# A change to a kernel

A Trainium2 kernel in raw Bass. Each change is traced through the code before it is run; then its result is given, and at the end why.

## The inputs

From the reference program:

~~~python
kernel_name = 'mk_conv_attn_hybrid_d2_conv_nchw128_r4_a0959e'
~~~

The reference program's inputs, by name, type and shape:

~~~text
x: float32 [32, 32, 16, 25]
L0_conv_A_learned: float32 [25, 25]
L0_conv_A_flat: float32 [25, 25]
L0_conv_A_intra: float32 [25, 25]
L0_conv_A_inter: float32 [25, 25]
L0_conv_Wgc: float32 [32, 32]
L0_conv_bn_gc: float32 [4, 32]
L0_conv_Wb1: float32 [8, 32]
L0_conv_bn_b1: float32 [4, 8]
L0_conv_Wt1: float32 [8, 8, 5]
L0_conv_bn_t1: float32 [4, 8]
L0_conv_Wb2: float32 [8, 32]
L0_conv_bn_b2: float32 [4, 8]
L0_conv_Wt2: float32 [8, 8, 5]
L0_conv_bn_t2: float32 [4, 8]
L0_conv_Wb3: float32 [8, 32]
L0_conv_bn_b3: float32 [4, 8]
L0_conv_bn_p3: float32 [4, 8]
L0_conv_Wb4: float32 [8, 32]
L0_conv_bn_b4: float32 [4, 8]
L1_attn_rotation_params: float32 [1024]
L1_attn_entangle_params: float32 [1024]
L1_attn_Wq: float32 [32, 32]
L1_attn_Wk: float32 [32, 32]
L1_attn_Wv: float32 [32, 32]
L1_ffn_W: float32 [32, 32]
L1_ffn_V: float32 [32, 32]
L1_ffn_gamma: float32 [32]
L1_ffn_beta: float32 [32]
~~~

## The kernel

This version passes the check below. Parts that the changes do not touch are left out, as marked.

~~~python
from contextlib import ExitStack
import numpy as np
import concourse.bass as bass
from concourse import mybir
F32 = mybir.dt.float32
BF16 = mybir.dt.bfloat16
I32 = mybir.dt.int32
ALU = mybir.AluOpType
ACT = mybir.ActivationFunctionType
B, C, T, V = 32, 32, 16, 25
N = T * V
NB = 4
G = B // NB
PAIRS = G // 2
P = NB * C
BR, CB, K = 4, C // 4, 5
CH = C // 2
TT, MT = 4, 100
OUTER = (-2, -1, 1, 2)
PAD = 4 * V
BN_EPS = LN_EPS = 1e-5
L = 10
NC = N // L
UNROLL = 5
# ... lines 25 to 33 stand in the diff
    for name, width in entries:
# ... lines 35 to 46 stand in the diff
        def sb(name, shape, dt=F32):
            return ctx.enter_context(nc.sbuf_tensor(name, shape, dt))
        def sem(name):
            return ctx.enter_context(nc.semaphore(name))
        cst = sb("cst", [P, ALL_W])
        def c_(name, rows=P):
# ... lines 53 to 62 stand in the diff
        wsc = sb("wsc", [P, P])
        diag = sb("diag", [P, P])
        flag = sb("flag", [1, 1], I32)
        ps = ctx.enter_context(nc.psum_tensor("ps", [P, 8, 512], F32))
        sq = [sb(f"sq{h}", [P, N])[:, :] for h in range(2)]
# ... lines 68 to 77 stand in the diff
            cut[0] += width
            return a if dt == F32 else a.bitcast(dt)
        xks = piece(2 * TT * P).rearrange("p (g n) -> p g n", g=2)
        xk = [xks[:, h, :] for h in range(2)]
        y0 = [piece(N) for _ in range(2)]
        y4 = [piece(N) for _ in range(2)]
# ... lines 84 to 91 stand in the diff
                  for _ in range(2))
        rk = [piece(N) for _ in range(2)]
        rq = [piece(N) for _ in range(2)]
# ... lines 95 to 117 stand in the diff
        def col(n, w=1, rows=P):
            return small[0:rows, n:n + w]
        rowsum, dmax, dln, dcol = (col(n, 1, MT) for n in range(4))
        bn_ln, bn_r, bn_s, bn_ms, bn_h = (col(4 + 3 * n, 3) for n in range(5))
        bn_s2, bn_h2 = col(19, 3), col(22, 3)
        mv, mm, tot, m2, vv, lnv, rsv, scl, msc, shf, okc = (
# ... lines 124 to 131 stand in the diff
        zeroed, abs_done, dve_c, act_c, pe_c, prep_done = (
            sem(n) for n in ("zeroed", "abs_done", "dve_c", "act_c", "pe_c", "prep_done"))
        (v_mixed, y0_ready, mixed, y_ready, branched, zp_ready, mx_ready, u_ready, u_act, pooled, tapped, ts_ready,
         t0_ready) = (
# ... lines 136 to 145 stand in the diff
                             "pv_done", "rden_ready", "nrm_ready", "t1_ready"))
        centered2, sq2_ready, var2_done, ln2_ready, rs2_ready, xl2_ready, wx_done, stat_ready = (
            sem(n) for n in ("centered2", "sq2_ready", "var2_done", "ln2_ready", "rs2_ready", "xl2_ready",
                             "wx_done", "stat_ready"))
        bn_c, bn_pe, bn_act, wsc_ready, start_ok, cmp_c, cmp_pe, flag_ok, added = (
            sem(n) for n in ("bn_c", "bn_pe", "bn_act", "wsc_ready", "start_ok", "cmp_c", "cmp_pe", "flag_ok",
                             "added"))
        pre = [sem("pre0"), sem("pre1")]
        y_ok = [sem("y_ok0"), sem("y_ok1")]
        CREDIT = 2
        CREDIT1 = 1
        CREDIT_DMA = 16
# ... lines 158 to 163 stand in the diff
            return tap_in[par][j][C * k:C * k + C, :], zp[par][C * j:C * j + C, o:o + N]
        def at(t, g):
            return t[:, bass.ds(g, 1), :].rearrange("p o n -> p (o n)")
        block = ctx.enter_context(nc.Block())
        @block.sync
        def _(sp):
# ... lines 170 to 179 stand in the diff
                    kpp, qpp = kp[par], qp[par]
                    for scratch, lo, hi, part in (
                            (dka, 0, 2, kpp[:, 0:1].to_broadcast([P, 2, N])),
                            (dka, 2, 4, kpp[:, 1:2].to_broadcast([P, 2, N])),
                            (dqa, 0, 2, qpp[:, 1:3]), (dqa, 2, 4, qpp[:, 1:3]),
                            (dkb, 0, 2, kpp[:, 0:3:2]),
                            (dqb, 0, 2, qpp[:, 0:2])):
                        sp.dma_start(scratch[bass.ds(g, 1), :, N * lo:N * hi].rearrange("o p (s n) -> (o p) s n", n=N),
# ... lines 188 to 221 stand in the diff
                    sp.dma_start(out[g:g + OUT_G].rearrange("g p n -> p g n"),
                                 outs[:, g:g + OUT_G, :]).then_inc(out_done, 16)
                sp.wait_ge(out_done, 16 * (G // OUT_G) * sums)
            store_output(1)
            sp.wait_ge(flag_ok, 1)
            with sp.If(sp.value_load(flag[0:1, 0:1], min_val=0, max_val=1) != 0):
                store_output(2)
# ... lines 229 to 235 stand in the diff
                nc.gpsimd.memset(t, v).then_inc(zeroed, 1)
            pool.wait_ge(zeroed, len(fills))
            pool.wait_ge(early_in, 16)
            with pool.Fori(0, PAIRS) as i:
                a, b, f = (ep[:, s, :] for s in range(3))
                pool.wait_ge(es_ready, 2 * i + 2 + CREDIT)
                pool.wait_ge(e_stored, 16 * i + CREDIT_DMA)
                nc.gpsimd.tensor_tensor(a, es, c_("not_first").to_broadcast([P, N]), ALU.mult).then_inc(e_step, 1)
                pool.wait_ge(e_step, 3 * i + 1)
                nc.gpsimd.tensor_tensor(es, es, a, ALU.add).then_inc(e_step, 1)
                pool.wait_ge(e_step, 3 * i + 2)
                nc.gpsimd.tensor_tensor(b, es, c_("third").to_broadcast([P, N]), ALU.mult).then_inc(e_step, 1)
                pool.wait_ge(e_step, 3 * i + 3)
                nc.gpsimd.tensor_tensor(f, es, b, ALU.add).then_inc(e_ready, 1)
            def values(g, par):
                nc.gpsimd.tensor_copy(vb[:, par, :], at(vst, g)).then_inc(vb_ready, 1)
            def residual(g):
# ... lines 253 to 258 stand in the diff
                for par in range(2):
                    residual(2 * i + par)
                    values(2 * i + 2 + par, par)
            residual(G - 2)
        @block.scalar
        def _(act):
            act.dma_start(cst[:, 0:LATE_W], consts[:, 0:LATE_W]).then_inc(late_in, 16)
            nc.scalar.preload_act_table_set("natural_log_exp_and_others")
            act.wait_ge(early_in, 16)
            nc.scalar.activation(dd, c_("al", MT), ACT.Abs, accum_out=rowsum)
            nc.scalar.activation(t2, c_("alT", MT), ACT.Abs).then_inc(abs_done, 1)
            nc.scalar.activation(bn_ln, c_("bn_v"), ACT.Ln, bias=c_("eps")).then_inc(act_c, 1)
            act.wait_ge(act_c, 1)
            nc.scalar.activation(bn_r, bn_ln, ACT.Exp, scale=-0.5).then_inc(act_c, 1)
# ... lines 273 to 275 left out
            nc.scalar.activation(dcol, dln, ACT.Exp, scale=-0.5).then_inc(act_c, 1)
# ... lines 277 to 282 left out
            def branches(i):
                for par in range(2):
                    act.wait_ge(branched, 2 * i + par + 1)
                    for lo, hi, f in ((0, 96, ACT.Relu), (96, P, ACT.Identity)):
                        last = nc.scalar.activation(zp[par][lo:hi, PAD:PAD + N], ps[lo:hi, 2 * par, 0:N], f,
                                                    bias=bn_h2[lo:hi, S_Z:S_Z + 1], scale=bn_s2[lo:hi, S_Z:S_Z + 1])
                    last.then_inc(zp_ready, 1)
                for par in range(2):
                    act.wait_ge(zp_ready, 2 * i + par + 1)
                    for k in ACT_TAPS:
                        last = nc.scalar.copy(*tap_input(par, 1, k))
# ... lines 294 to 300 left out
            def squares(i):
# ... lines 302 to 304 left out
            def inverse_roots(i):
                for par in range(2):
                    act.wait_ge(var_done, 2 * i + par + 1)
                    nc.scalar.activation(rstd[par], ps[:, 5 + 2 * par, 0:N], ACT.Ln,
                                         bias=c_("eps")).then_inc(ln_ready, 1)
                for par in range(2):
                    act.wait_ge(ln_ready, 2 * i + par + 1)
                    nc.scalar.activation(rstd[par], rstd[par], ACT.Exp, scale=-0.5).then_inc(rstd_ready, 1)
            def kq_firsts(i):
                for par in range(2):
                    g = 2 * i + par
                    act.wait_ge(kq_done, g + 1)
                    act.wait_ge(kq_stored[par], 96 * i + CREDIT_DMA)
                    for parts, slot, s, n, ready in ((kp, K_AT[0], sqk, 4, k1_ready), (qp, Q_AT[0], sqq, 5, q1_ready)):
                        nc.scalar.copy(parts[par][:, slot, :], ps[:, n + 2 * par, 0:N])
                        nc.scalar.activation(s[par], ps[:, n + 2 * par, 0:N], ACT.Square).then_inc(ready, 1)
            def v_and_squares(i):
# ... lines 322 to 328 stand in the diff
                    nc.scalar.copy(es[lo:hi], ps[lo:hi, 5 + 2 * par, 0:N]).then_inc(es_ready, 1)
            y_relu(0)
            branches(0)
            t_relu(0)
            with act.Fori(0, PAIRS - 1) as i:
                squares(i)
                y_relu(i + 1)
                inverse_roots(i)
                branches(i + 1)
                kq_firsts(i)
# ... lines 339 to 351 stand in the diff
                    act.wait_ge(centered2, g + 1)
                    nc.scalar.activation(sq2, ps[:, 6, 0:N], ACT.Square).then_inc(sq2_ready, 1)
                elif step == 1:
                    act.wait_ge(var2_done, g + 1)
                    nc.scalar.activation(rs2, ps[:, 7, 0:N], ACT.Ln, bias=c_("eps")).then_inc(ln2_ready, 1)
                else:
                    act.wait_ge(ln2_ready, g + 1)
                    nc.scalar.activation(rs2, rs2, ACT.Exp, scale=-0.5).then_inc(rs2_ready, 1)
            def weights(g, par):
# ... lines 361 to 380 stand in the diff
                    if u:
                        outer(0, 0, u - 1)
            weights(1, 1)
# ... lines 384 to 390 stand in the diff
            for step in range(3):
                norm2(G - 1, step)
            act.wait_ge(bn_c, 4)
            nc.scalar.activation(lnv, vv, ACT.Ln, bias=c_("eps")).then_inc(bn_act, 1)
            act.wait_ge(bn_act, 1)
            nc.scalar.activation(rsv, lnv, ACT.Exp, scale=-0.5).then_inc(bn_act, 1)
# ... lines 397 to 399 left out
            def steps(base, count):
                with act.Fori(0, count // UNROLL) as i:
                    for k, bank in enumerate(BANKS):
                        s = UNROLL * i + k
                        for h in range(2):
                            act.wait_ge(pre[h], base + s + 1)
                            nc.scalar.activation(
                                yb[:, bass.ds(s + 1, 1), 4 * h:4 * h + 4, :].rearrange("p o g c -> p (o g c)"),
                                ps[:, 4 * h + bank, 0:HALF], ACT.Sigmoid, bias=shf).then_inc(y_ok[h], 1)
# ... lines 409 to 415 left out
        def _(dve):
# ... lines 417 to 421 left out
            dve.wait_ge(early_in, 16)
# ... lines 423 to 433 left out
            link(nc.vector.scalar_tensor_tensor(out=ia, in0=ps[0:MT, 2, 0:MT], scalar=dcol,
                                                in1=c_("ident", MT)[:, 0:MT], op0=ALU.mult, op1=ALU.add))
            dve.wait_ge(pe_c, 3)
            nc.vector.tensor_copy(mlo[:, 0, :], ps[0:MT, 2, 0:MT])
            link(nc.vector.tensor_copy(t2, ps[0:MT, 3, 0:MT]))
            dve.wait_ge(pe_c, 6)
# ... lines 440 to 446 stand in the diff
                    nc.vector.tensor_copy(y0[par], ps[:, 2 * par, 0:N]).then_inc(y0_ready, 1)
            def tap_inputs(i):
                for par in range(2):
# ... lines 450 to 454 left out
                    for j in range(2):
                        for k in range(len(OUTER)):
                            if j == 0 or k not in ACT_TAPS:
                                last = nc.vector.tensor_copy(*tap_input(par, j, k))
                        last.then_inc(u_ready, 1)
# ... lines 460 to 462 left out
            def add_x(i):
                for par in range(2):
                    dve.wait_ge(tapped, 2 * i + par + 1)
                    nc.vector.scalar_tensor_tensor(out=ts[par], in0=ps[:, 2 * par + 1, 0:N],
                                                   scalar=bn_s2[:, S_POST:S_POST + 1], in1=at(t0, 2 * i + par),
                                                   op0=ALU.mult, op1=ALU.add).then_inc(ts_ready, 1)
            def norm(i):
                for par in range(2):
                    g = 2 * i + par
                    dve.wait_ge(rstd_ready, g + 1)
                    nc.vector.tensor_tensor(xl[par], ps[:, 4 + 2 * par, 0:N], rstd[par],
                                            ALU.mult).then_inc(xl_ready, 1)
            def rests(i):
                for par in range(2):
# ... lines 477 to 481 left out
                    nc.vector.tensor_tensor(rq[par], ps[:, 5 + 2 * par, 0:N], qp[par][:, Q_AT[0], :],
                                            ALU.subtract).then_inc(rq_ready, 1)
            def parts(i):
                for par in range(2):
                    g = 2 * i + par
                    for n, (r, p, slots) in enumerate(((rk, kp, K_AT), (rq, qp, Q_AT))):
                        dve.wait_ge((rk_ready, rq_ready)[n], g + 1)
                        nc.vector.tensor_copy(p[par][:, slots[1], :], r[par]).then_inc(seconds, 1)
                    for n, (r, p, slots) in enumerate(((rk, kp, K_AT), (rq, qp, Q_AT))):
# ... lines 491 to 496 stand in the diff
            add_x(0)
            with dve.Fori(0, PAIRS - 1) as i:
                y_copy(i + 1)
                norm(i)
                tap_inputs(i + 1)
# ... lines 502 to 525 stand in the diff
            def quotient(g, first=False):
                dve.wait_ge(pv_done, g + 1)
                dve.wait_ge(rden_ready, g + 1)
                if not first:
                    dve.wait_ge(t1_ready, g)
# ... lines 531 to 537 stand in the diff
                dve.wait_ge(wx_done, g + 1)
                nc.vector.bn_stats(at(stat, g), ps[:, 7, 0:N]).then_inc(stat_ready, 1)
# ... lines 540 to 547 stand in the diff
                        reciprocals(g - 1, first=not norms)
                    if products and u == 4:
                        quotient(g - 1, first=not norms)
                    if norms and u == 3:
                        norm2(g - 2)
            dve.wait_ge(e_done, G)
            attend(0, 0, False, False)
            attend(1, 1, True, False)
# ... lines 556 to 563 stand in the diff
            nc.vector.tensor_tensor(t0[:, G - 1, :], t0[:, G - 1, :], nrm, ALU.add).then_inc(t1_ready, 1)
            norm2(G - 1)
# ... lines 566 to 577 left out
            nc.vector.tensor_tensor(m2, tot[:, 0:1], tot[:, 0:1], ALU.mult).then_inc(cmp_c, 1)
# ... lines 579 to 581 left out
            blink(nc.vector.tensor_tensor(scl, rsv, c_("gamma"), ALU.mult))
            blink(nc.vector.tensor_scalar(diag[:, :], c_("ident"), scl, None, ALU.mult))
            blink(nc.vector.tensor_tensor(msc, tot[:, 0:1], scl, ALU.mult))
            blink(nc.vector.tensor_tensor(shf, c_("beta"), msc, ALU.subtract))
            nc.vector.memset(yb[:, 0, :, :], 0.0).then_inc(start_ok, 1)
# ... lines 587 to 596 left out
            def add_residual():
                with dve.Fori(0, L // UNROLL) as i:
                    for k in range(UNROLL):
                        j = UNROLL * i + k
                        for h in range(2):
                            dve.wait_ge(y_ok[h], L + j + 1 + CREDIT)
                        nc.vector.tensor_tensor(by_step(outs, j), by_step(t0, j),
                                                yb[:, bass.ds(j + 1, 1), :, :].rearrange("p o g c -> p (o g c)"),
                                                ALU.add).then_inc(added, 1)
            add_residual()
            dve.wait_ge(cmp_c, 3)
            nc.vector.tensor_tensor(yd, yb[:, L, :, :], ys, ALU.subtract).then_inc(cmp_c, 1)
            dve.wait_ge(cmp_c, 4)
            nc.vector.tensor_tensor(ys, yd, yd, ALU.mult).then_inc(cmp_c, 1)
            dve.wait_ge(cmp_c, 5)
            nc.vector.tensor_scalar(yd, ys, MEET, None, ALU.is_le, ALU.add, accum_out=okc).then_inc(cmp_c, 1)
# ... lines 613 to 616 left out
            with dve.If(dve.value_load(flag[0:1, 0:1], min_val=0, max_val=1) != 0):
                with dve.Fori(0, NC - 1) as k:
                    chain(2 * L + L * k)
                for h in range(2):
                    dve.wait_ge(y_ok[h], 2 * L + L * (NC - 1) + CREDIT)
                dve.wait_ge(out_done, 16 * (G // OUT_G))
                add_residual()
# ... lines 624 to 630 stand in the diff
            pe.wait_ge(dve_c, 2)
            mm_(ps[0:MT, 2, 0:MT], t2, dd, start=True, stop=True).then_inc(pe_c, 1)
            pe.wait_ge(dve_c, 9)
            mm_(ps[0:MT, 2, 0:MT], c_("intraT", MT), ia, start=True, stop=True).then_inc(pe_c, 1)
            mm_(ps[0:MT, 3, 0:MT], c_("interT", MT), ia, start=True, stop=True).then_inc(pe_c, 1)
            pe.wait_ge(dve_c, 10)
            mm_(ps[0:MT, 0, 0:MT], c_("flatT", MT), t2, start=True, stop=True).then_inc(pe_c, 1)
            pe.wait_ge(late_in, 16)
            mm_(ps[:, 6, 0:P], c_("rotT"), c_("wqT"), start=True, stop=True).then_inc(pe_c, 1)
            mm_(ps[:, 7, 0:P], c_("entT"), c_("wkT"), start=True, stop=True).then_inc(pe_c, 1)
            pe.wait_ge(prep_done, 1)
            def mix_v(i):
                pe.wait_ge(x_tok_in, 16 * i + 16)
                for par in range(2):
                    if not isinstance(i, int):
                        pe.wait_ge(zp_ready, 2 * i + par - 1)
                    for tt in range(TT):
                        for h in range(2):
                            o = P * tt + NB * CH * h
                            last = mm_(ps[NB * CH * h:NB * CH * (h + 1), 2 * par, MT * tt:MT * tt + MT],
                                       xk[par][0:MT, o:o + NB * CH], mlo[:, h, :], start=True, stop=True,
                                       skip_group_check=True)
                    last.then_inc(v_mixed, 1)
            def mix_c(i):
                for par in range(2):
# ... lines 656 to 658 left out
                    mm_(ps[:, 2 * par + 1, 0:N], c_("mix"), y0[par], start=True, stop=True).then_inc(mixed, 1)
            def branches(i):
                for par in range(2):
                    pe.wait_ge(y_ready, 2 * i + par + 1)
                    mm_(ps[:, 2 * par, 0:N], c_("branch"), y4[par], start=True, stop=True).then_inc(branched, 1)
            def taps(i):
                for par in range(2):
# ... lines 666 to 673 left out
                    mm_(ps[:, 2 * par + 1, 0:N], c_("middle"), zp[par][:, PAD:PAD + N],
                        start=False, stop=True).then_inc(tapped, 1)
            def center(i):
                for par in range(2):
# ... lines 678 to 683 stand in the diff
                    g = 2 * i + par
                    pe.wait_ge(sq_ready, g + 1)
                    pe.wait_ge(es_ready, g + 1)
                    mm_(ps[:, 5 + 2 * par, 0:N], c_("mean"), sq[par], start=True, stop=True).then_inc(var_done, 1)
            def project_kq(i):
                for par in range(2):
                    pe.wait_ge(xl_ready, 2 * i + par + 1)
                    mm_(ps[:, 4 + 2 * par, 0:N], aq[:, 1, :], xl[par], start=True, stop=True)
                    mm_(ps[:, 5 + 2 * par, 0:N], aq[:, 0, :], xl[par], start=True, stop=True).then_inc(kq_done, 1)
            def project_v(i):
# ... lines 694 to 702 stand in the diff
                        o = 2 * C * par + C * n
                        last = mm_(ps[o:o + C, 5 + 2 * par, 0:N], c_("sel"), s[par], start=True, stop=True,
                                   skip_group_check=True)
                    last.then_inc(e_done, 1)
# ... lines 707 to 710 left out
            with pe.Fori(0, PAIRS - 1) as i:
                mix_v(i + 1)
                center(i)
                mix_c(i + 1)
                variance(i)
                branches(i + 1)
# ... lines 717 to 753 stand in the diff
                mm_(ps[:, 6, 0:N], c_("center"), at(t0, g), start=True, stop=True).then_inc(centered2, 1)
            def variance2(g):
                pe.wait_ge(sq2_ready, g + 1)
                pe.wait_ge(stat_ready, g + 1)
# ... lines 758 to 799 stand in the diff
            variance2(G - 1)
            wx(G - 1)
            pe.wait_ge(bn_c, 3)
            mm_(ps[:, 5, 0:2], c_("avg4"), mm, start=True, stop=True).then_inc(bn_pe, 1)
            pe.wait_ge(bn_c, 6)
            mm_(ps[:, 6, 0:P], c_("w"), diag[:, :], start=True, stop=True).then_inc(bn_pe, 1)
            pe.wait_ge(wsc_ready, 1)
            def steps(base, sweep, count):
                with pe.Fori(0, count // UNROLL) as i:
                    for k, bank in enumerate(BANKS):
# ... lines 810 to 812 left out
                        for h in range(2):
                            pe.wait_ge(y_ok[h], base + s + 1)
# ... lines 815 to 817 left out
                        for h in range(2):
                            pe.wait_ge(y_ok[h], base + s + CREDIT)
# ... lines 820 to 830 left out
def _blocks(a, n):
    r, c = a.shape
    m = np.zeros((n * r, n * c), a.dtype)
    for k in range(n):
        m[k * r:k * r + r, k * c:k * c + c] = a
    return m
def _constants(i):
    f = np.float32
    m = np.zeros((P, ALL_W), f)
    def put(name, a):
        o, w = COLUMNS[name]
        a = np.asarray(a)
        assert a.shape[1] == w, name
        m[0:a.shape[0], o:o + w] = a
# ... lines 845 to 850 left out
    for j, name in enumerate(("bn_b1", "bn_b2", "bn_b3", "bn_b4")):
        bn[:, C * j:C * j + C, 1] = np.tile(i["L0_conv_" + name], (1, NB))
# ... lines 853 to 861 left out
    r = np.arange(P)[:, None] % RB
    put("not_first", np.where(np.isin(r, (1, 2)), -1, 0).astype(f))
    put("third", np.where(r == 2, -1, 0).astype(f))
    put("gamma", np.tile(i["L1_ffn_gamma"], NB)[:, None])
# ... lines 866 to 871 stand in the diff
    middle = np.zeros((BR, NB, CB, NB, BR, CB), f)
    for b in range(NB):
        mix[:, b, :, b] = i["L0_conv_Wgc"].T.reshape(2, CH, C)
# ... lines 875 to 887 left out
    mean = np.full((C, C), 1 / C, f)
# ... lines 889 to 899 left out
    put("avg4", np.tile(np.eye(C, dtype=f) / NB, (NB, NB)))
# ... lines 901 to 915 left out
~~~

## The check

Each version is built for the chip and then run in the instruction-level simulator with its race detector on. The run must end, and the outputs must be finite and agree with the reference within bounds. A version can fail by a data race, a semaphore race, a deadlock, NaN or inf, wrong values, a read of memory that it has not written, or a refusal by the build. The simulator fills memory that was never written with NaN and refuses most reads of bytes that still belong to an earlier tile. The race detector takes semaphore waits and drains, with what follows from them, as order. Queue order serves between TensorE's matmuls and transposes, except in the row-tile case below; on another engine it does not order a compute instruction's write after an earlier compute instruction's read, whatever the distance. It also counts as data races, when nothing orders them, two engines on one PSUM bank and 32-partition quadrant, reads included; two matmuls from different row tiles of one tiling mode into one bank and quadrant; and two Pool instructions in which different Q7 cores both read or both write the same 16 partitions, the cores being counted from each operand's start partition. A wait on an engine's compute instruction covers its earlier compute instructions. Most reads of SBUF or PSUM bytes last written under another tensor's name are refused, padding included.

## Change 1, to the kernel above

~~~diff
--- before.py
+++ after.py
@@ -25,9 +25,15 @@
 BANKS = (0, 1, 2, 3, 1)
 COLS = G * NC
 HALF = COLS // 2
-PROB = NB * TT * N
+FULL = N // P
+TAIL = N - FULL * P
+TILES = NB * FULL + 1
+UNITS = (TILES + 1) // 2
+ADDS = NB * (FULL - 1)
+PROB = TILES * N
 RB = 8
 TWO_ONES = float(np.frombuffer(np.uint32(0x3F803F80).tobytes(), np.float32)[0])
+ARENA = 12600
 MEET = (2.0 ** -18) ** 2
 COLUMNS = {}
 def _place(at, *entries):
@@ -35,12 +41,13 @@
         COLUMNS[name] = (at, width)
         at += width
     return at
-MIX_AT = _place(0, ("center", P), ("mean", P), ("wT", P), ("w", P), ("vT", P), ("avg4", P))
+MIX_AT = _place(0, ("center", P), ("mean", P), ("wT", P), ("w", P), ("vT", P), ("avg4", P), ("tail_ones", P))
 LATE_W = _place(MIX_AT, ("mix", P), ("branch", P), ("taps", 2 * P), ("middle", P), ("rotT", P), ("wqT", P),
                 ("entT", P), ("wkT", P), ("wvT", P), ("sel", C))
 KEEP_AT = _place(LATE_W, ("al", MT), ("alT", MT), ("intraT", MT), ("interT", MT), ("flatT", MT))
 ALL_W = _place(KEEP_AT, ("ident", P), ("bn_g", 3), ("bn_b", 3), ("bn_m", 3), ("bn_v", 3), ("keep", 3), ("pass", 3),
-               ("not_first", 1), ("third", 1), ("gamma", 1), ("beta", 1), ("eps", 1), ("ones", C))
+               ("not_first", 1), ("third", 1), ("gamma", 1), ("beta", 1), ("eps", 1), ("in_tail", 1),
+               ("ones", C))
 assert KEEP_AT - MIX_AT >= NB * N
 def build(nc, x_tok, x, consts, out):
     with ExitStack() as ctx:
@@ -53,10 +60,14 @@
             o, w = COLUMNS[name]
             return cst[0:rows, o:o + w]
         t0 = sb("t0", [P, G, N])
-        vst = sb("vst", [MT, G, 4 * P])
-        stacks = sb("stacks", [P, 4 * B * N // 2])
-        arena = sb("arena", [P, 2 * PROB + N])
-        vb = sb("vb", [MT, 2, 4 * P])
+        vst = sb("vst", [P, G, 4 * P])
+        ka, kb, qa, qb = ([sb(f"{name}{h}", [P, NB, N], BF16) for h in range(2)] for name in ("ka", "kb", "qa", "qb"))
+        xl2 = sb("xl2", [P, G, N])
+        yb = sb("yb", [P, L + 1, G, NC])
+        ys, yd = (sb(name, [P, G, NC])[:, :, :] for name in ("ys", "yd"))
+        outs = sb("outs", [P, G, N])
+        arena = sb("arena", [P, ARENA])
+        vb = sb("vb", [P, 2, 4 * P])
         prep = sb("prep", [P, 2 * P + 5 * MT])
         small = sb("small", [P, 64])
         stat = sb("stat", [P, G, 6])
@@ -68,10 +79,6 @@
         aq = prep[:, 0:2 * P].rearrange("p (k n) -> p k n", k=2)
         mlo = prep[0:MT, 2 * P:2 * P + 2 * MT].rearrange("p (k n) -> p k n", k=2)
         t2, ia, dd = (prep[0:MT, 2 * P + n * MT:2 * P + n * MT + MT] for n in (2, 3, 4))
-        def stack(n):
-            w = B * N // 2
-            return stacks[:, n * w:(n + 1) * w].bitcast(BF16).rearrange("p (b n) -> p b n", n=N)
-        ka, kb, qa, qb = (stack(n) for n in range(4))
         cut = [0]
         def piece(width, dt=F32):
             a = arena[:, cut[0]:cut[0] + width]
@@ -84,8 +91,8 @@
         zp = [piece(N + 2 * PAD) for _ in range(2)]
         tap_in = [[piece(N) for _ in range(2)] for _ in range(2)]
         mx, ts = y0, y4
-        assert cut[0] <= PROB
-        cut[0] = PROB
+        at_1 = max(cut[0], PROB)
+        cut[0] = at_1
         rstd = [piece(N) for _ in range(2)]
         xl = [piece(N) for _ in range(2)]
         kp, qp = ([piece(3 * N // 2, BF16).rearrange("p (s n) -> p s n", n=N) for _ in range(2)]
@@ -95,23 +102,12 @@
         es = piece(N)
         ep = piece(3 * N // 2, BF16).rearrange("p (s n) -> p s n", n=N)
         sqk, sqq = sq, rstd
-        assert cut[0] <= 2 * PROB + N
-        prob = [arena[0:MT, h * PROB:(h + 1) * PROB].rearrange("p (b k n) -> p b k n", b=NB, k=TT)
-                for h in range(2)]
-        rden = arena[:, 2 * PROB:2 * PROB + N]
-        psum = cst[0:MT, MIX_AT:MIX_AT + NB * N].rearrange("p (b n) -> p b n", b=NB)
+        assert max(cut[0], at_1 + PROB + N) <= ARENA
+        prob = [arena[:, o:o + PROB].rearrange("p (k n) -> p k n", k=TILES) for o in (0, at_1)]
+        rden = arena[:, at_1 + PROB:at_1 + PROB + N]
+        psum = cst[:, MIX_AT:MIX_AT + NB * N].rearrange("p (b n) -> p b n", b=NB)
         nrm, sq2 = sq
         rs2 = prep[:, 0:N]
-        xl2 = stacks[:, 0:G * 2 * N].rearrange("p (g n) -> p g n", g=G)
-        def xs(g):
-            return xl2[:, bass.ds(g, 1), 0:N].rearrange("p o n -> p (o n)")
-        at_y = B * N // 2
-        yb = stacks[:, at_y:at_y + (L + 1) * COLS].rearrange("p (s g c) -> p s g c", s=L + 1, g=G)
-        at_y += (L + 1) * COLS
-        ys, yd = (stacks[:, at_y + n * COLS:at_y + (n + 1) * COLS].rearrange("p (g c) -> p g c", g=G)
-                  for n in range(2))
-        at_y += 2 * COLS
-        outs = stacks[:, at_y:at_y + G * N].rearrange("p (g n) -> p g n", n=N)
         dka, dqa, dkb, dqb = (nc.dram_tensor(name, [G, P, n * N], BF16, kind="Internal").ap()
                               for name, n in (("dka", 4), ("dqa", 4), ("dkb", 2), ("dqb", 2)))
         de = nc.dram_tensor("de", [PAIRS, P, N], BF16, kind="Internal").ap()
@@ -124,8 +120,8 @@
             col(25, 2), col(27, 2), col(29, 2), *(col(n) for n in range(31, 39)))
         S_GC, S_Z, S_POST = 0, 1, 2
         K_AT, Q_AT = (0, 1, 2), (1, 2, 0)
-        early_in, late_in, x_tok_in, x_in, one_rows, e_rows_in, e_stored, out_done = (
-            sem(n) for n in ("early_in", "late_in", "x_tok_in", "x_in", "one_rows", "e_rows_in",
+        early_in, late_in, x_tok_in, x_in, one_rows, e_stored, out_done = (
+            sem(n) for n in ("early_in", "late_in", "x_tok_in", "x_in", "one_rows",
                              "e_stored", "out_done"))
         kq_stored = [sem("kq_stored0"), sem("kq_stored1")]
         stack_in = [sem("stack_in0"), sem("stack_in1")]
@@ -136,10 +132,10 @@
             sem(n) for n in ("v_mixed", "y0_ready", "mixed", "y_ready", "branched", "zp_ready", "mx_ready",
                              "u_ready", "u_act", "pooled", "tapped", "ts_ready", "t0_ready"))
         (centered, sq_ready, var_done, ln_ready, rstd_ready, xl_ready, kq_done, k1_ready, q1_ready, rk_ready,
-         rq_ready, seconds, parts_ready, v_done, v_ready, e_done, es_ready, e_step, e_ready) = (
+         rq_ready, seconds, parts_ready, v_done, v_ready, tail_ready, e_done, es_ready, e_step, e_ready) = (
             sem(n) for n in ("centered", "sq_ready", "var_done", "ln_ready", "rstd_ready", "xl_ready", "kq_done",
                              "k1_ready", "q1_ready", "rk_ready", "rq_ready", "seconds", "parts_ready", "v_done",
-                             "v_ready", "e_done", "es_ready", "e_step", "e_ready"))
+                             "v_ready", "tail_ready", "e_done", "es_ready", "e_step", "e_ready"))
         (s_done, e1_done, p_ready, part_sum, psum_ready, sums_done, vb_ready, pv_done, rden_ready, nrm_ready,
          t1_ready) = (
             sem(n) for n in ("s_done", "e1_done", "p_ready", "part_sum", "psum_ready", "sums_done", "vb_ready",
@@ -158,6 +154,10 @@
         OUT_G = 2
         def by_step(t, s):
             return t[:, :, :].rearrange("p g (c s) -> p s (g c)", s=L)[:, bass.ds(s, 1), :].rearrange("p o n -> p (o n)")
+        def tiles(u):
+            return 2 * u, min(2 * u + 2, TILES)
+        def slot(par, u):
+            return (par * UNITS + u) % 2
         ACT_TAPS = (2, 3)
         def tap_input(par, j, k):
             o = PAD + V * OUTER[k] * (j + 1)
@@ -170,10 +170,7 @@
             sp.dma_start(cst[:, LATE_W:], consts[:, LATE_W:]).then_inc(early_in, 16)
             def load_tokens(i):
                 sp.dma_start(xks[0:MT], x_tok[2 * i:2 * i + 2].rearrange("g p n -> p g n")).then_inc(x_tok_in, 16)
-            def block_in(dst, first, rows, src, g, done):
-                sp.dma_start(dst[first:first + rows, bass.ds(NB * g, NB), :], src).then_inc(done, 16)
-            def stack(i):
-                later = not isinstance(i, int) or i > 0
+            def store(i):
                 for par in range(2):
                     g = 2 * i + par
                     sp.wait_ge(parts_ready, 2 * g + 2)
@@ -188,34 +185,36 @@
                                      part).then_inc(kq_stored[par], 16)
                 sp.wait_ge(e_ready, i + 1 + CREDIT1)
                 sp.dma_start(de[bass.ds(i, 1)].rearrange("o p n -> p (o n)"), ep[:, 2, :]).then_inc(e_stored, 16)
-                for par in range(2):
-                    g = 2 * i + par
-                    if later:
-                        sp.wait_ge(stack_in[par], 16 * 4 * i)
-                    sp.wait_ge(kq_stored[par], 96 * i + 96 + CREDIT_DMA)
-                    for dst, scratch, n in ((ka, dka, 4), (qa, dqa, 4), (kb, dkb, 2), (qb, dqb, 2)):
-                        block_in(dst, 0, n * C, scratch[bass.ds(g, 1)].rearrange(
-                            "o (b c) (s n) -> (c s) (o b) n", b=NB, n=N), g, stack_in[par])
-                if later:
-                    sp.wait_ge(e_rows_in, 16 * 4 * i)
+            def load_operands(i, par):
+                g = 2 * i + par
+                sp.wait_ge(kq_stored[par], 96 * i + 96 + CREDIT_DMA)
                 sp.wait_ge(e_stored, 16 * i + 16 + CREDIT_DMA)
+                for dst, scratch, n in ((ka, dka, 4), (qa, dqa, 4), (kb, dkb, 2), (qb, dqb, 2)):
+                    sp.dma_start(dst[par][0:n * C, :, :], scratch[bass.ds(g, 1)].rearrange(
+                        "o (b c) (s n) -> (c s) (o b) n", b=NB, n=N)).then_inc(stack_in[par], 16)
                 rows = de[bass.ds(i, 1)].rearrange("o (g h b r) n -> g h r (o b) n", g=2, h=2, b=NB)
-                for par in range(2):
-                    block_in(kb, 2 * C, 3, rows[par, 0, 0:3], 2 * i + par, e_rows_in)
-                    block_in(qb, 2 * C + 3, 3, rows[par, 1, 0:3], 2 * i + par, e_rows_in)
+                for h, (dst, row) in enumerate(((kb, 2 * C), (qb, 2 * C + 3))):
+                    sp.dma_start(dst[par][row:row + 3, :, :], rows[par, h, 0:3]).then_inc(stack_in[par], 16)
             load_tokens(0)
             sp.dma_start(t0[:, :, :], x.rearrange("g p n -> p g n")).then_inc(x_in, 16)
             for s in (*kq_stored, e_stored):
                 sp.sem_inc(s, CREDIT_DMA)
-            sp.wait_ge(zeroed, 6)
-            sp.dma_start(kb[67:70, :, :], qb[64:67, :, :]).then_inc(one_rows, 16)
+            sp.wait_ge(zeroed, 8)
+            for h in range(2):
+                sp.dma_start(kb[h][67:70, :, :], qb[h][64:67, :, :]).then_inc(one_rows, 16)
+            sp.wait_ge(one_rows, 32)
             for i in range(PAIRS - 1):
                 sp.wait_ge(v_mixed, 2 * i + 2)
                 load_tokens(i + 1)
-                if i >= 2:
-                    stack(i - 2)
-            with sp.Fori(PAIRS - 3, PAIRS) as i:
-                stack(i)
+            store(0)
+            for par in range(2):
+                load_operands(0, par)
+            with sp.Fori(1, PAIRS) as i:
+                store(i)
+            with sp.Fori(1, PAIRS) as i:
+                for par in range(2):
+                    sp.wait_ge(s_done, UNITS * (2 * i + par - 1))
+                    load_operands(i, par)
             def store_output(sums):
                 sp.wait_ge(added, L * sums)
                 for g in range(0, G, OUT_G):
@@ -229,7 +228,9 @@
         @block.gpsimd
         def _(pool):
             fills = [(zp[h][:, o:o + PAD], 0.0) for h in range(2) for o in (0, PAD + N)]
-            fills += [(t[64:96, :, :].rearrange("p b n -> p (b n)").bitcast(F32), v) for t, v in ((kb, 0.0), (qb, TWO_ONES))]
+            fills += [(t[h][64:96, :, :].rearrange("p b n -> p (b n)").bitcast(F32), v)
+                      for t, v in ((kb, 0.0), (qb, TWO_ONES)) for h in range(2)]
+            fills.append((vst[:, :, P * FULL:], 0.0))
             for n, (t, v) in enumerate(fills):
                 if n:
                     pool.wait_ge(zeroed, n)
@@ -253,6 +254,7 @@
                 pool.wait_ge(nrm_ready, g + 1)
                 nc.gpsimd.tensor_tensor(at(t0, g), at(t0, g), nrm, ALU.add).then_inc(t1_ready, 1)
             pool.wait_ge(v_ready, G + CREDIT)
+            pool.wait_ge(tail_ready, G + CREDIT)
             for par in range(2):
                 values(par, par)
             with pool.Fori(0, PAIRS - 1) as i:
@@ -322,7 +324,8 @@
                 for par in range(2):
                     g = 2 * i + par
                     act.wait_ge(v_done, g + 1)
-                    nc.scalar.copy(at(vst, g), ps[0:MT, 4 + 2 * par, :]).then_inc(v_ready, 1)
+                    nc.scalar.copy(vst[:, bass.ds(g, 1), 0:P * FULL].rearrange("p o n -> p (o n)"),
+                                   ps[:, 4 + 2 * par, 0:P * FULL]).then_inc(v_ready, 1)
                     act.wait_ge(e_done, g + 1)
                     act.wait_ge(e_ready, i + 1)
                     lo, hi = 2 * C * par, 2 * C * (par + 1)
@@ -339,13 +342,15 @@
                 t_relu(i + 1)
                 v_and_squares(i)
             def inner(g, par, u):
-                act.wait_ge(s_done, 8 * g + u + 1)
-                nc.scalar.activation(prob[par][:, u // 2, 2 * (u % 2):2 * (u % 2) + 2, :],
-                                     ps[0:MT, 2 * (u % 2):2 * (u % 2) + 2, 0:N], ACT.Exp,
+                act.wait_ge(s_done, UNITS * g + u + 1)
+                lo, hi = tiles(u)
+                o = 2 * slot(par, u)
+                nc.scalar.activation(prob[par][:, lo:hi, :], ps[:, o:o + hi - lo, 0:N], ACT.Exp,
                                      scale=2.0).then_inc(e1_done, 1)
             def outer(g, par, u):
-                act.wait_ge(e1_done, 8 * g + u + 1)
-                p = prob[par][:, u // 2, 2 * (u % 2):2 * (u % 2) + 2, :]
+                act.wait_ge(e1_done, UNITS * g + u + 1)
+                lo, hi = tiles(u)
+                p = prob[par][:, lo:hi, :]
                 nc.scalar.activation(p, p, ACT.Exp).then_inc(p_ready, 1)
             def norm2(g, step):
                 if step == 0:
@@ -361,20 +366,19 @@
                 first = isinstance(g, int)
                 if not first:
                     act.wait_ge(pv_done, g - 1)
-                for u in range(8):
+                for u in range(UNITS):
                     if first and g == 1 and u == 2:
                         for h in range(2):
                             act.wait_ge(kq_stored[h], 96 * PAIRS + CREDIT_DMA)
-                    if first and g == 1 and u == 6:
-                        act.wait_ge(e_stored, 16 * PAIRS + CREDIT_DMA)
                     inner(g, par, u)
                     if u:
                         outer(g, par, u - 1)
                     elif not first or g:
-                        outer(g - 1, 1 - par, 7)
+                        outer(g - 1, 1 - par, UNITS - 1)
                     if not first and u in (1, 3, 4):
                         norm2(g - 2, (1, 3, 4).index(u))
-            for step, first, end in ((squares, 0, 2), (inverse_roots, 2, 3), (kq_firsts, 3, 5), (v_and_squares, 5, 8)):
+            for step, first, end in ((squares, 0, 2), (inverse_roots, 2, 3), (kq_firsts, 3, 5),
+                                       (v_and_squares, 5, UNITS)):
                 step(PAIRS - 1)
                 for u in range(first, end):
                     inner(0, 0, u)
@@ -384,7 +388,7 @@
             with act.Fori(1, PAIRS) as i:
                 for par in range(2):
                     weights(2 * i + par, par)
-            outer(G - 1, 1, 7)
+            outer(G - 1, 1, UNITS - 1)
             norm2(G - 2, 0)
             norm2(G - 2, 1)
             norm2(G - 2, 2)
@@ -440,7 +444,7 @@
             nc.vector.tensor_copy(mlo[:, 1, :], ps[0:MT, 0, 0:MT])
             nc.vector.tensor_copy(aq[:, 0, :], ps[:, 6, 0:P])
             nc.vector.tensor_copy(aq[:, 1, :], ps[:, 7, 0:P]).then_inc(prep_done, 1)
-            dve.wait_ge(zeroed, 4)
+            dve.wait_ge(zeroed, 9)
             def y_copy(i):
                 for par in range(2):
                     dve.wait_ge(v_mixed, 2 * i + par + 1)
@@ -491,6 +495,16 @@
                         dve.wait_ge(seconds, 2 * g + n + 1)
                         nc.vector.tensor_tensor(p[par][:, slots[2], :], r[par], p[par][:, slots[1], :],
                                                 ALU.subtract).then_inc(parts_ready, 1)
+            def tail_values(i):
+                for par in range(2):
+                    g = 2 * i + par
+                    dve.wait_ge(v_done, g + 1)
+                    for b in range(NB):
+                        o = P * FULL + C * b
+                        last = nc.vector.tensor_scalar(
+                            vst[C * b:C * b + C, bass.ds(g, 1), o:o + C].rearrange("p o n -> p (o n)"),
+                            ps[C * b:C * b + C, 4 + 2 * par, o:o + C], c_("in_tail")[C * b:C * b + C], None, ALU.mult)
+                    last.then_inc(tail_ready, 1)
             dve.wait_ge(x_in, 16)
             y_copy(0)
             tap_inputs(0)
@@ -502,24 +516,29 @@
                 rests(i)
                 add_x(i + 1)
                 parts(i)
+                tail_values(i)
             norm(PAIRS - 1)
             rests(PAIRS - 1)
             parts(PAIRS - 1)
+            tail_values(PAIRS - 1)
             def add_tiles(g, par, u):
-                p = prob[par][:, u // 2, :, :]
-                dst = psum[:, u // 2, :]
-                n = 12 * g + 3 * (u // 2)
-                dve.wait_ge(p_ready, 8 * g + u + 1)
-                if u % 2 == 0:
-                    nc.vector.tensor_tensor(dst, p[:, 0, :], p[:, 1, :], ALU.add).then_inc(part_sum, 1)
-                else:
-                    for k in (2, 3):
-                        dve.wait_ge(part_sum, n + k - 1)
-                        nc.vector.tensor_tensor(dst, dst, p[:, k, :], ALU.add).then_inc(part_sum, 1)
+                dve.wait_ge(p_ready, UNITS * g + u + 1)
+                for t in range(*tiles(u)):
+                    b, k = divmod(t, FULL)
+                    if b == NB or k == 0:
+                        continue
+                    dst = psum[:, b, :]
+                    if k == 1:
+                        a = prob[par][:, t - 1, :]
+                    else:
+                        a = dst
+                        dve.wait_ge(part_sum, ADDS * g + (FULL - 1) * b + k - 1)
+                    nc.vector.tensor_tensor(dst, a, prob[par][:, t, :], ALU.add).then_inc(part_sum, 1)
             def reciprocals(g, first=False):
                 dve.wait_ge(sums_done, g + 1)
                 if first:
-                    dve.wait_ge(e_stored, 16 * PAIRS + CREDIT_DMA)
+                    for h in range(2):
+                        dve.wait_ge(kq_stored[h], 96 * PAIRS + CREDIT_DMA)
                 else:
                     dve.wait_ge(nrm_ready, g)
                 nc.vector.reciprocal(rden, ps[:, 5, 0:N]).then_inc(rden_ready, 1)
@@ -531,7 +550,7 @@
                 nc.vector.tensor_tensor(nrm, ps[:, 4, 0:N], rden, ALU.mult).then_inc(nrm_ready, 1)
             def norm2(g):
                 dve.wait_ge(rs2_ready, g + 1)
-                nc.vector.tensor_tensor(xs(g).rearrange("p (s c) -> p s c", s=L),
+                nc.vector.tensor_tensor(at(xl2, g).rearrange("p (s c) -> p s c", s=L),
                                         ps[:, 6, 0:N].rearrange("p (c s) -> p s c", s=L),
                                         rs2.rearrange("p (c s) -> p s c", s=L), ALU.mult).then_inc(xl2_ready, 1)
             def stats(g):
@@ -540,8 +559,8 @@
             def attend(g, par, products, norms):
                 if products:
                     dve.wait_ge(sums_done, g)
-                for u in range(8):
-                    if u == 7 and norms:
+                for u in range(UNITS - 1):
+                    if u == UNITS - 2 and norms:
                         stats(g - 2)
                     add_tiles(g, par, u)
                     if products and u == 1:
@@ -556,8 +575,8 @@
             with dve.Fori(1, PAIRS) as i:
                 for par in range(2):
                     attend(2 * i + par, par, True, True)
+            reciprocals(G - 1)
             norm2(G - 2)
-            reciprocals(G - 1)
             stats(G - 2)
             quotient(G - 1)
             dve.wait_ge(nrm_ready, G)
@@ -624,7 +643,7 @@
         @block.tensor
         def _(pe):
             mm_ = nc.tensor.matmul
-            for s in (v_ready, es_ready, *y_ok):
+            for s in (v_ready, tail_ready, es_ready, *y_ok):
                 pe.sem_inc(s, CREDIT)
             for s in (e_ready, xl2_ready, stat_ready):
                 pe.sem_inc(s, CREDIT1)
@@ -678,6 +697,7 @@
                     g = 2 * i + par
                     pe.wait_ge(t0_ready, g + 1)
                     pe.wait_ge(v_ready, g + 1)
+                    pe.wait_ge(tail_ready, g + 1)
                     mm_(ps[:, 4 + 2 * par, 0:N], c_("center"), at(t0, g), start=True, stop=True).then_inc(centered, 1)
             def variance(i):
                 for par in range(2):
@@ -694,9 +714,13 @@
                 for par in range(2):
                     g = 2 * i + par
                     pe.wait_ge(rk_ready, g + 1)
-                    for tt in range(TT):
-                        last = mm_(ps[0:MT, 4 + 2 * par, P * tt:P * tt + P], xl[par][:, MT * tt:MT * tt + MT],
-                                   c_("wvT"), start=True, stop=True, skip_group_check=True)
+                    for k in range(FULL):
+                        mm_(ps[:, 4 + 2 * par, P * k:P * k + P], xl[par][:, P * k:P * k + P], c_("wvT"),
+                            start=True, stop=True, skip_group_check=True)
+                    for b in range(NB):
+                        o = P * FULL + C * b
+                        last = mm_(ps[C * b:C * b + C, 4 + 2 * par, o:o + C], xl[par][:, N - C:N],
+                                   c_("wvT")[:, C * b:C * b + C], start=True, stop=True, skip_group_check=True)
                     last.then_inc(v_done, 1)
                     pe.wait_ge(rq_ready, g + 1)
                     for n, s in enumerate((sqk, sqq)):
@@ -717,37 +741,44 @@
                 project_kq(i)
                 taps(i + 1)
                 project_v(i)
-            def scores(g, u):
+            def scores(g, par, u):
                 if u >= 2 or not isinstance(g, int) or g > 0:
-                    pe.wait_ge(e1_done, 8 * g + u - 1)
-                for k in range(2):
-                    o = MT * (2 * (u % 2) + k)
-                    dst = ps[0:MT, 2 * (u % 2) + k, 0:N]
-                    for kk, qq, rows, first in ((ka, qa, P, True), (kb, qb, 96, False)):
-                        last = mm_(dst, kk[0:rows, bass.ds(NB * g + u // 2, 1), o:o + MT].rearrange("p o n -> p (o n)"),
-                                   qq[0:rows, bass.ds(NB * g + u // 2, 1), :].rearrange("p o n -> p (o n)"),
-                                   start=first, stop=not first)
+                    pe.wait_ge(e1_done, UNITS * g + u - 1)
+                for t in range(*tiles(u)):
+                    bank = 2 * slot(par, u) + t % 2
+                    if t < TILES - 1:
+                        blocks = [(0, t // FULL, P * (t % FULL), P)]
+                    else:
+                        blocks = [(C * b, b, N - C, C) for b in range(NB)]
+                    for row, b, o, keys in blocks:
+                        for kk, qq, rows, first in ((ka, qa, P, True), (kb, qb, 96, False)):
+                            last = mm_(ps[row:row + keys, bank, 0:N],
+                                       kk[par][0:rows, b, o:o + keys], qq[par][0:rows, b, :],
+                                       start=first, stop=not first, skip_group_check=True)
                 last.then_inc(s_done, 1)
-            def sums(g, first):
-                pe.wait_ge(part_sum, 12 * g + 12)
+            def sums(g, par, first):
+                pe.wait_ge(part_sum, ADDS * (g + 1))
+                pe.wait_ge(p_ready, UNITS * (g + 1))
                 if not first:
                     pe.wait_ge(rden_ready, g)
                 for b in range(NB):
-                    last = mm_(ps[C * b:C * b + C, 5, 0:N], c_("ones", MT), psum[:, b, :], start=True, stop=True,
-                               skip_group_check=True)
-                last.then_inc(sums_done, 1)
+                    mm_(ps[C * b:C * b + C, 5, 0:N], c_("ones"), psum[:, b, :], start=True, stop=False,
+                        skip_group_check=True)
+                mm_(ps[:, 5, 0:N], c_("tail_ones"), prob[par][:, TILES - 1, :], start=False, stop=True,
+                    skip_group_check=True).then_inc(sums_done, 1)
             def products(g, par, k, first):
-                if k in (0, 2):
-                    pe.wait_ge(p_ready, 8 * g + 7 + k // 2)
                 if k == 0:
                     pe.wait_ge(vb_ready, g + 1)
                     if not first:
                         pe.wait_ge(nrm_ready, g)
+                pe.wait_ge(p_ready, UNITS * g + (TILES - 1 - FULL + k) // 2 + 1)
+                if k == FULL:
+                    mm_(ps[:, 4, 0:N], vb[:, par, P * k:P * k + P], prob[par][:, TILES - 1, :], start=False, stop=True,
+                        skip_group_check=True).then_inc(pv_done, 1)
+                    return
                 for b in range(NB):
-                    last = mm_(ps[C * b:C * b + C, 4, 0:N], vb[:, par, P * k + C * b:P * k + C * b + C],
-                               prob[par][:, b, k, :], start=(k == 0), stop=(k == TT - 1), skip_group_check=True)
-                if k == TT - 1:
-                    last.then_inc(pv_done, 1)
+                    mm_(ps[C * b:C * b + C, 4, 0:N], vb[:, par, P * k + C * b:P * k + C * b + C],
+                        prob[par][:, FULL * b + k, :], start=(k == 0), stop=False, skip_group_check=True)
             def center2(g):
                 pe.wait_ge(t1_ready, g + 1)
                 pe.wait_ge(xl2_ready, g + 1)
@@ -758,42 +789,39 @@
                 mm_(ps[:, 7, 0:N], c_("mean"), sq2, start=True, stop=True).then_inc(var2_done, 1)
             def wx(g):
                 pe.wait_ge(xl2_ready, g + 1 + CREDIT1)
-                mm_(ps[:, 7, 0:N], c_("wT"), xs(g), start=True, stop=True).then_inc(wx_done, 1)
+                mm_(ps[:, 7, 0:N], c_("wT"), at(xl2, g), start=True, stop=True).then_inc(wx_done, 1)
             def attend(g, par, prods, norms):
-                for u in range(8):
-                    scores(g, u)
+                for u in range(UNITS):
+                    scores(g, par, u)
                     if norms and u == 0:
                         center2(g - 2)
-                    if prods and 1 <= u < 5:
+                    if prods and 1 <= u <= FULL + 1:
                         products(g - 1, 1 - par, u - 1, first=not norms)
                     if prods and u == 2:
-                        sums(g - 1, first=not norms)
+                        sums(g - 1, 1 - par, first=not norms)
                     if norms and u == 2:
                         variance2(g - 2)
-                    if norms and u == 7:
+                    if norms and u == UNITS - 1:
                         wx(g - 2)
-            pe.wait_ge(one_rows, 16)
-            pe.wait_ge(stack_in[0], 16 * 4)
-            pe.wait_ge(e_rows_in, 16 * 4)
-            for step, first, end in ((center, 0, 2), (variance, 2, 3), (project_kq, 3, 5), (project_v, 5, 8)):
+            pe.wait_ge(stack_in[0], 96)
+            for step, first, end in ((center, 0, 2), (variance, 2, 3), (project_kq, 3, 5), (project_v, 5, UNITS)):
                 step(PAIRS - 1)
                 for u in range(first, end):
-                    scores(0, u)
+                    scores(0, 0, u)
             pe.wait_ge(v_ready, G + CREDIT)
             pe.wait_ge(es_ready, G + CREDIT)
-            pe.wait_ge(stack_in[1], 16 * 4)
+            pe.wait_ge(stack_in[1], 96)
             attend(1, 1, True, False)
             with pe.Fori(1, PAIRS) as i:
-                pe.wait_ge(e_rows_in, 16 * 4 * i + 16 * 4)
-                for par in range(2):
-                    g = 2 * i + par
-                    pe.wait_ge(stack_in[par], 16 * 4 * i + 16 * 4)
+                for par in range(2):
+                    g = 2 * i + par
+                    pe.wait_ge(stack_in[par], 96 * i + 96)
                     attend(g, par, True, True)
             center2(G - 2)
-            for k in range(TT):
+            for k in range(FULL + 1):
                 products(G - 1, 1, k, False)
                 if k == 1:
-                    sums(G - 1, False)
+                    sums(G - 1, 1, False)
                     variance2(G - 2)
             wx(G - 2)
             center2(G - 1)
@@ -866,6 +894,9 @@
     put("beta", np.tile(i["L1_ffn_beta"], NB)[:, None])
     put("eps", np.full((P, 1), LN_EPS, f))
     put("ones", np.ones((P, C), f))
+    in_tail = (np.arange(P)[:, None] % C >= C - TAIL).astype(f)
+    put("in_tail", in_tail)
+    put("tail_ones", in_tail * _blocks(np.ones((C, C), f), NB))
     mix = np.zeros((2, NB, CH, NB, C), f)
     branch = np.zeros((P, BR, NB, CB), f)
     taps = np.zeros((len(OUTER), NB, CB, 2, NB, BR, CB), f)
~~~

### Trace

1. Hunks in order.
 - Constants: FULL=3, TAIL=16, TILES=13, UNITS=7, ADDS=8, PROB=5200, ARENA=12600.
 - Columns: `tail_ones`, `in_tail` added.
 - Buffers: `stacks` is split into ka/kb/qa/qb pairs, xl2, yb, ys/yd, outs; vst and vb go to 128 rows.
 - Arena: prob, rden and psum views move.
 - Semaphores: `e_rows_in` goes, `tail_ready` comes.
 - SP: `store` and `load_operands` replace `stack`.
 - Pool: 9 fills, one more wait.
 - ACT: vst copy of 384 columns, 7 units, e_stored wait dropped.
 - DVE: `tail_values`, new `add_tiles`, reciprocals wait on kq_stored.
 - PE: project_v, scores, sums and products by 128-key tiles, with `tail_ready` in center.
 - Host: the two new constants.

2. Space. cst is 2892 columns, 11568 B. With t0 12800, vst 16384, operands 8 x 3200 = 25600, xl2 12800, yb 14080, ys/yd 2560, outs 12800, arena 50400, vb 4096, prep 3024, sq 3200 and the small ones, the total is near 171000 B against about 212992. It fits.

3. Arena cuts. xks 1024, y0 and y4 1600, zp 1200, tap_in 1600 end at 5424, so `at_1` = 5424. Then rstd 800, xl 800, kp/qp 2400, rk/rq 1600, es 400, ep 600 end at 12024. `at_1 + PROB + N` = 11024. Both are under 12600.

4. Does prob[1] overwrite live data? It spans 5424..10624: rstd, xl, kp/qp, rk, rq[0]. Units 0 and 1 touch rstd and xl, whose last readers are PE matmuls in project_v ahead of scores(1), which `s_done` covers. Unit 2 onward touches kp and later, and ACT waits `kq_stored[h], 96 * PAIRS + CREDIT_DMA` first. Those stores followed `parts_ready`, so the DVE readers of rk and rq are done. es and ep start at 11024, beyond it, so the dropped e_stored wait guarded nothing here.

5. rden is 10624..11024, exactly rq[1]. `reciprocals(first=True)` waits for both kq_stored totals, which follow the DVE reads. The psum view, columns 896..2496, covers wvT and sel, but DVE waits `e_done, G` before attend.

6. Fills: 4 for zp, 4 for kb/qb, 1 for vst. SP waits 8, which covers kb and qb; DVE waits 9 before any tail write; Pool waits 9 before reading vst. `one_rows` reaches 32 on SP before any operand load, so PE's `stack_in` wait implies it after its own wait was removed.

7. Do the stack_in counts match? load_operands issues 4 + 2 DMAs = 96. PE waits 96, then `96 * i + 96`: 192 at i=1, 384 at i=3. Reloading g=2 waits s_done 7 (all of scores 0), g=3 waits 14, g=7 waits 42 (scores 5 done). Each buffer is free by then.

8. Could the kq_stored wait for load i=1 (208) be met by later stores? ACT's `kq_firsts(i)` waits `96 * i + CREDIT_DMA` before k1_ready, and store(i) waits parts_ready, so store(i-1) has landed before store(i) is issued. No mixing.

9. Startup order on SP. load_tokens(3) needs v_mixed 6, that is mix_v(2) at the head of PE trip 1. Trip 0's waits on kq_stored, v_ready, tail_ready, es_ready and e_ready are met by credits, so store(0) is reached. No cycle.

10. Scores. Global unit n = 7g+u uses slot n%2, and PE waits e1_done >= n-1, so unit n-2 was read. Tile 12 goes alone into one bank with four quadrant blocks, each with its own start, so the has_written clearing stays within its quadrant. For g=1, u=0 the slot is 1: banks 2 and 3, matching inner's `o`.

11. project_v. Three 128-wide matmuls fill columns 0..383 of bank 4+2par; four column-tile matmuls put `xl[:, N-C:N]` into partitions 32b.., columns 384+32b... `last.then_inc(v_done, 1)` covers all seven, as matmuls complete in order.

12. Who reads that bank afterwards? ACT: `act.wait_ge(v_done, g + 1)`, then `nc.scalar.copy(vst[...], ps[:, 4 + 2 * par, 0:P * FULL])`, all four quadrants. DVE: `dve.wait_ge(v_done, g + 1)`, then four `tensor_scalar` reads of `ps[C * b:C * b + C, 4 + 2 * par, o:o + C]`. For g=0 this is bank 4, every quadrant, on both engines. The columns differ (0..383 against 384..511), but the PSUM page of the Trainium skill says that ScalarE and VectorE reads of one bank and quadrant collide even at disjoint columns.

13. Does some wait order the pair? DVE side: before tail_values(0) come parts(0), waiting rk_ready, rq_ready and `seconds`, and add_x(1), waiting tapped; none comes from ACT's vst copy, and tail_values never waits v_ready. ACT side: before its copy it waits only v_done, and tail_ready is not waited on by ACT. PE waits both v_ready and tail_ready in center(i+1), but that orders only the next matmul into the bank. At g=1 ACT has also waited e_done and e_ready, neither of which comes from DVE's tail read. Trips 1 and 2 and the tail call for pair 3 have the same form, with bank 6 for par 1. Nothing closes it: both engines are released by the same v_done increment.

14. Remaining places. In products, k=0..3 wait p_ready 7g+5, +6, +6, +7, covering tiles 9+k. Accumulation starts per quadrant at k=0, and the full-width k=3 matmul adds to it. In sums, part_sum 8(g+1) matches 2 adds x 4 batches. Tail rows: keys 368..399 with rows j>=16 kept, so keys 384..399 count once, in both vst and `tail_ones`. DVE's tail write has SBUF output and scalar in one quadrant and one PSUM input, which is legal.

15. Weighing. Values, space, counts and reuse hold on the printed lines. The one fault is step 13: an unordered ScalarE read and VectorE read of bank 4 (then 6), met at the first pair, long before any output. As a happens-before finding it applies on every schedule. The forecast is a data race by PSUM bank conflict.

Verdict before the run: it fails with a data race (chance of passing: 6 in 100).

### Result

The version failed with a data race.

~~~text
PsumBankConflict: PSUM bank conflict (core 0): DVE READ(ps) and the earlier Activation READ(ps) both use PSUM bank 4, partitions 0-31, and nothing orders them: the earlier instruction is Activation instruction #46 and engine DVE is only synchronized with Activation instructions through #43.
Prior Instruction I-484 : ACT TensorCopy out=[dt.float32@vst_set:R[Activation_tmp_489][[4096, 128], [1, 384]]] in=[dt.float32@ps_set+2048:[[4096, 128], [1, 384]]]  update:S[v_ready]++1
Current Instruction I-1258 : DVE TensorScalarPtr out=[dt.float32@vst_set:R[DVE_tmp_1256][[4096, 32], [1, 32]]] in=[dt.float32@ps_set+2432:[[4096, 32], [1, 32]], dt.float32@cst_set+2859:[[2892, 32], [1, 1]]] op0=AluOpType.mult reverse0=False op1=AluOpType.bypass reverse1=False apply_transpose=False is_tensor_scalar_addr=False is_scalar_tensor_tensor=False is_tensor_tensor_scan=False negate_second_output=False 
~~~

## Trying a fix

Step 13 already found this fault. Activation I-484 copies columns 0..383 of bank 4 and DVE I-1258 reads `ps` from 2432, column 384, on partitions 0-31. Both are released by `v_done`; DVE is synchronized only through Activation #43, short of #46. `tail_values` must await that copy's `v_ready`, credits included.

~~~diff
--- before.py
+++ after.py
@@ -499,5 +499,5 @@
                 for par in range(2):
                     g = 2 * i + par
-                    dve.wait_ge(v_done, g + 1)
+                    dve.wait_ge(v_ready, g + 1 + CREDIT)
                     for b in range(NB):
                         o = P * FULL + C * b
~~~

With two credits, `v_ready` reaches g + 3 only after the copy for g, which itself followed `v_done`, so both bank 4 and bank 6 pairs are ordered. The new risk is a cycle: the copy for par 1 also needs `e_done` and `e_ready`, but these rest on earlier-pair stores and on DVE work before `tail_values`. No count or space changes. What remains is a second fault hidden behind the first. Chance of passing: 82 in 100.

The patched version passed the check.

The run confirms that the added order passes the checker and that no deadlock or second fault follows; the patched version was not run on a chip. The patch cures the fault. It gives up the overlap of the tail read with ScalarE's copy, and the par 1 read also waits for the par 0 `es` copy ahead of it in ScalarE's program. A ScalarE wait for `tail_ready, g + 1 + CREDIT` before its copy, in place of this patch and with DVE's `v_done` wait kept, would be another place (not run); with both waits each engine would wait for the other.

## Why change 1 failed

The PSUM page of the Trainium skill decides the case: two engines on one bank and quadrant collide, reads against reads and disjoint columns included. Before the change ScalarE alone read the V projection out of that bank, so `v_done` sufficed.

A chip would be harmed if the reads overlap. Nothing in the failing version prevents it, but how often they would is not known (not run). The page reports `PSUM_COLLISION`, status 1004 and mostly wrong data for the colliding readers.

The trace in hindsight. The forecast was right, and steps 12 and 13 decided it.

The message confirms the absence of order in step 13 for the first pair; bank 6 and the later trips have the same form, but the message does not name them. The patched version passes with only that wait altered, which settles for the checker the doubts about space, arena reuse, load counts, startup order and tail masking in steps 2 to 11 and 14. The common release by `v_done` was read from printed lines, not guessed.

To carry over. When a change gives a second engine part of the evacuation of a PSUM bank, check that one engine's read is ordered after the other's completion, directly or through other waits, for every shared bank and quadrant. A common wait on the producing matmul does not order the two readers, even at disjoint columns.
